# A change to a kernel

A Trainium2 kernel in raw Bass. Each change is traced through the code before it is run; then its result is given, and at the end why.

## The inputs

The reference program's inputs, by name, type and shape:

~~~text
x: float32 [6250, 128]
src: int32 [106250]
dst: int32 [106250]
edge_weight: float32 [106250]
L0_gnn_W1: float32 [257, 128]
L0_gnn_b1: float32 [128]
L0_gnn_W2: float32 [128, 128]
L0_gnn_b2: float32 [128]
L0_gnn_U1: float32 [256, 128]
L0_gnn_c1: float32 [128]
L0_gnn_U2: float32 [128, 128]
L0_gnn_c2: float32 [128]
L1_gnn_factors: float32 [6250, 128]
L1_gnn_Wm: float32 [256, 128]
L1_gnn_bm: float32 [128]
L1_gnn_Wc: float32 [256, 128]
L1_gnn_bc: float32 [128]
L2_gnn_W: float32 [4, 128, 32]
L2_gnn_a_l: float32 [4, 32]
L2_gnn_a_r: float32 [4, 32]
L3_gnn_W_in: float32 [2, 128, 128]
L3_gnn_W_out: float32 [2, 128, 128]
~~~

## The kernel

This version passes the check below. Parts that the changes do not touch are left out, as marked.

~~~python
from contextlib import ExitStack
import concourse.bass as bass
from concourse import mybir
P = 128
E = 106250
N = 6250
F = 128
HEADS = 4
HID = F // HEADS
EB = 512
CT = EB // P
NB = -(-E // EB)
NB += -NB % CT
EP = NB * EB
T = EP // P
TC = -(-T // P)
TL = T - (TC - 1) * P
NG = -(-N // EB)
NT = NG * CT
NP = NT * P
SLOTS = 4
STRETCH = 8
assert NB % (2 * STRETCH) == 0 and STRETCH * CT * 4 == P
BIG = 3.0e38
FAR = 1.0e6
LN_EPS = 1e-5
ALU = mybir.AluOpType
ACT = mybir.ActivationFunctionType
F32 = mybir.dt.float32
BF16 = mybir.dt.bfloat16
I32 = mybir.dt.int32
# ... lines 32 to 36 left out
        for lag, f in pieces:
# ... lines 38 to 46 left out
                    f(r + d // unroll if d // unroll else r, d % unroll)
    for i in range(main, n + last):
        alone(i)
def gnn_program(nc, a, out):
    ctx = ExitStack()
    def sb(name, shape, dt=F32):
        return ctx.enter_context(nc.sbuf_tensor(name, shape, dt))
    def ps(name):
        return ctx.enter_context(nc.psum_tensor(name, [P, EB], F32))
    def sem(name):
        return ctx.enter_context(nc.semaphore(name))
    def dram(name, shape, dt=F32):
        return nc.dram_tensor(name, shape, dt, kind="Internal").ap()
    with ctx:
# ... lines 61 to 67 left out
        send_d = dram("sender_table", [NP, F])
        factor_d = dram("factor_table", [NP, F])
        att_d = dram("attention_table", [NP, F + HEADS])
        scan_d = dram("scan_rows", [EP, F])
        att_scan_d = dram("attention_scan_rows", [EP, F + HEADS])
        ident = sb("ident", [P, P])
        x_nm = sb("x_nm", [P, NT, F])
        xT = sb("xT", [P, NP])
        src_cols = sb("src_cols", [P, T], I32)
# ... lines 77 to 82 left out
        eps = sb("eps", [P, 1])
# ... lines 84 to 89 left out
        w_in = sb("w_in", [P, 2, F]); w_out = sb("w_out", [P, 2, F])
        idx = [sb(f"idx{s}", [P, CT], I32) for s in range(2 * STRETCH)]
        scatter_idx = [sb(f"scatter_idx{s}", [P, CT], I32) for s in range(2)]
        gath_all = sb("gath", [P, 2 * STRETCH, CT, F + HEADS])
        gath = [gath_all[:, s, :, :] for s in range(2 * STRETCH)]
        recv = [sb(f"recv{s}", [P, CT, F]) for s in range(SLOTS)]
        meta = [sb(f"meta{s}", [P, 3, EB], BF16) for s in range(SLOTS)]
        rows = [sb(f"rows{s}", [P, CT, F + HEADS]) for s in range(SLOTS)]
        same = [sb(f"same{s}", [P, CT, P]) for s in range(2)]
        hid = [sb(f"hid{s}", [P, EB]) for s in range(2)]
        scan = [sb(f"scan{s}", [P, EB]) for s in range(2)]
        den = [sb(f"den{s}", [P, EB]) for s in range(2)]
        RT = STRETCH * CT
        NS = NB // STRETCH
        over_head = sb("over_head", [P, RT * P])
        tile_of = sb("tile_of", [P, RT]); head_of = sb("head_of", [P, HEADS]); head_ofT = sb("head_ofT", [HEADS, P])
        bar_c = sb("bar_c", [P, NS, P], BF16); first_c = sb("first_c", [P, NS, P], BF16); last_bar = sb("last_bar", [HEADS, T], BF16)
        small = sb("small", [P, 16, P])
        em, weight_em, sum_em, factor_c = ([small[:, 4 * b + i, :] for b in range(2)] for i in range(4))
        max_in, below_c, drop_c, weight_c, sum_in, left_c, sum_c = (small[:, 8 + i, :] for i in range(7))
        wrow = [small[0:1, 4 * s:4 * s + 4, :].rearrange("p a b -> p (a b)") for s in range(SLOTS)]
        max_c = sb("max_c", [P, P + 1])
# ... lines 112 to 114 left out
        stats = sb("stats", [P, CT, 6]); mv = [sb(f"mv{s}", [P, CT, 2]) for s in range(2)]; std = [sb(f"std{s}", [P, CT]) for s in range(2)]; rstd = sb("rstd", [P, CT])
        head_sum = sb("head_sum", [P, CT * HEADS])
        bank = [ps(f"bank{k}") for k in range(8)]
        agg, aggT, y_nm, prod = recv[0:2], scan, recv[2:4], [sb(f"prod{s}", [P, EB]) for s in range(2)]
        xT_new, recv_o = den, same
        firsts = x_new
        v_done = sem("v_done")
        a_done = sem("a_done")
        node_got = [sem(f"node_got{s}") for s in range(2)]
# ... lines 124 to 154 left out
        out_done = sem("out_done")
# ... lines 156 to 167 left out
        e_back = sem("e_back"); e_back_free = sem("e_back_free")
        e_rows = sem("e_rows")
        stored = [sem(f"stored{s}") for s in range(SLOTS)]
        t_gathered = [sem(f"t_gathered{s}") for s in range(2 * STRETCH)]
        t_idx = sem("t_idx"); t_gath_free = sem("t_gath_free")
        t_marks = sem("t_marks")
        t_er = sem("t_er"); t_er_free = sem("t_er_free")
        t_cb_free = sem("t_cb_free")
        t_em = sem("t_em"); t_last = sem("t_last"); t_carry = sem("t_carry"); t_dlast = sem("t_dlast"); t_dcarry = sem("t_dcarry")
        t_sum = sem("t_sum"); t_weighted = sem("t_weighted")
        t_scoreT = sem("t_scoreT"); t_lastT = sem("t_lastT"); t_carryT = sem("t_carryT"); t_dlastT = sem("t_dlastT")
        t_dcarryT = sem("t_dcarryT")
        t_sumT = sem("t_sumT")
        t_below = sem("t_below"); t_exp_v = sem("t_exp_v")
        t_exp_p = sem("t_exp_p")
        e_idx_free = sem("e_idx_free")
        def part(q, s, unroll, n):
            lo = q * (unroll * n) + s * n
            return slice(lo, lo + n) if isinstance(q, int) else bass.ds(lo, n)
        with ExitStack() as pctx:
            def psb(name, shape, dt=F32):
                return pctx.enter_context(nc.sbuf_tensor(name, shape, dt))
# ... lines 190 to 206 left out
            node_i = psb("node_i", [P, NT], I32)
# ... lines 208 to 215 left out
            start_t = psb("start_t", [NT, P])
            end_t = psb("end_t", [NT, P])
            found = xT[:, :].rearrange("p (t k) -> p t k", k=P)
            filled = sem("prep_filled"); zeroed = sem("prep_zeroed"); zero_ready = sem("prep_zero_ready")
            loaded = sem("prep_loaded"); ident_done = sem("ident_done")
            marked = sem("prep_marked"); written = sem("prep_written"); turned = sem("prep_turned")
            rows_f_ready = sem("prep_rows_f_ready"); p_done = sem("p_done"); turn_free = sem("prep_turn_free")
            dst_written = sem("prep_dst_written"); lasts_in = sem("prep_lasts_in"); tiles_ready = sem("prep_tiles_ready")
            found_in = sem("prep_found_in"); start_ready = sem("prep_start_ready"); start_out = sem("prep_start_out")
            start_written = sem("prep_start_written"); end_in = sem("prep_end_in"); back_ready = sem("prep_back_ready")
            weights_in = sem("weights_in"); heads_ready = sem("prep_heads_ready"); dst_ready = sem("prep_dst_ready"); scores_ready = sem("prep_scores_ready")
            wm_in = sem("wm_in"); fac_in = [sem(f"fac_in{s}") for s in range(SLOTS)]
            fac_last = same[0]; fac_last_ready = sem("fac_last_ready")
            fac_turned = sem("fac_turned"); fac_tab = sem("fac_tab")
            facT = sem("facT"); fac_bank_free = sem("fac_bank_free")
            fac_stored = [sem(f"fac_stored{s}") for s in range(2)]
            full = (TC - 1) * P
            rest = E // P - full
            left = E % P
            with nc.Block() as block:
                @block.sync
                def _(sp):
# ... lines 238 to 283 left out
                            sp.dma_start(meta_d[m, at].rearrange("(p k) -> p k", k=P), r[0:n, c, :]).then_inc(written, 16)
                    sp.dma_start(weight_d[0:1, E:EP], zeros[0:1, 0:EP - E]).then_inc(written, 16)
                    sp.dma_start(weight_d[0, 0:E].rearrange("(p k) -> p k", k=1250), a["edge_weight"].rearrange("(p k) -> p k", k=1250)).then_inc(written, 16)
                    sp.wait_ge(start_out, 1)
                    sp.sem_inc(start_out, -1)
                    sp.dma_start(start_d[0, 0:NP].rearrange("(t p) -> t p", p=P), start_t[:, :]).then_inc(start_written, 16)
                    sp.dma_start(start_d[0:1, NP:NP + P], tail[:, :]).then_inc(start_written, 16)
# ... lines 291 to 303 left out
                    sp.dma_start(x_nm[0:N - whole * P, whole, :], a["x"][whole * P:N, :]).then_inc(n_load, 16)
                    sp.wait_ge(n_load, 32)
                    sp.sem_inc(n_load, -32)
                    for free, n in ((n_gath_free, 2), (n_agg_free, 2), (n_rows_free, 2), (n_x_bank_free, 1), (n_bank_free[7], 1), (n_bank_free[5], 1), (n_bank_free[3], 1),
                                    (e_gath_free, SLOTS), (e_recv_free, SLOTS), (e_meta_free, SLOTS), (e_same_free, 2),
                                    (e_pre_free, 2), (e_hid_free, 2), (e_msg_free, 2), (e_scan_free, 2), (e_back_free, 2),
                                    (t_er_free, 1), (t_cb_free, 1), (t_gath_free, 2 * STRETCH)):
# ... lines 311 to 357 left out
                def _(pool):
# ... lines 359 to 363 left out
                    pool.memset(eps[:, :], LN_EPS).then_inc(p_done, 1)
                    pool.memset(over_head[:, :], 0.0).then_inc(p_done, 1)
                    pool.memset(tail[:, :], float(EP)).then_inc(p_done, 1)
                    pool.iota(node_i[:, :], pattern=[[P, NT]], base=0, channel_multiplier=1).then_inc(p_done, 1)
                    pool.wait_ge(p_done, 7)
                    pool.sem_inc(p_done, -7)
                    pool.sem_inc(filled, 1)
                    pool.affine_select(out=ident[:, :], in_=ident[:, :], compare_op=ALU.not_equal, fill=1.0, base=0,
                                       pattern=[[-1, P]], channel_multiplier=1).then_inc(ident_done, 1)
                    pool.affine_select(out=over_head[:, :], in_=over_head[:, :], compare_op=ALU.not_equal, fill=1.0, base=0,
                                       pattern=[[-1, RT * HEADS], [0, HID]], channel_multiplier=1).then_inc(ident_done, 1)
                    last_row = pool.to_reg(T - 1)
                    pool.wait_ge(tiles_ready, 1)
                    pool.sem_inc(tiles_ready, -1)
                    for t in range(NT):
# ... lines 379 to 382 left out
                def _(v):
# ... lines 384 to 396 left out
                    chain(v.memset(max_carry[:, :], 0.0))
                    chain(v.memset(sum_carry[:, :], 0.0))
                    v.wait_ge(loaded, 16 * (6 + TC))
                    v.tensor_copy(dst_f[:, :, :], dst_r[:, :, :]).then_inc(v_done, 1)
                    v.tensor_copy(prev_f[:, :], prev_r[:, :]).then_inc(v_done, 1)
                    v.tensor_copy(first_dst[:, :], dst_r[:, :, 0]).then_inc(v_done, 1)
                    v.tensor_copy(node_f[:, :], node_i[:, :]).then_inc(v_done, 1)
                    v.wait_ge(v_done, 4)
                    v.sem_inc(v_done, -4)
                    v.sem_inc(dst_ready, 1)
                    v.tensor_tensor(goes[:, :, 1:P], dst_f[:, :, 1:P], dst_f[:, :, 0:P - 1], ALU.is_equal).then_inc(v_done, 1)
                    v.tensor_tensor(goes[:, :, 0], dst_f[:, :, 0], prev_f[:, :], ALU.is_equal).then_inc(v_done, 1)
# ... lines 409 to 415 left out
                    v.wait_ge(v_done, TC)
                    v.sem_inc(v_done, -TC)
                    chain(v.tensor_copy(rank_b[:, :, :], rank_f[:, :, :]))
                    chain(v.tensor_scalar(begins[:, :, :], rank_f[:, :, :], 0.0, None, ALU.is_equal))
                    chain(v.tensor_tensor(begins[:, :, :], begins[:, :, :], goes[:, :, 0:1].to_broadcast([P, TC, P]), ALU.mult))
                    chain(v.tensor_scalar(first_b[:, :, :], begins[:, :, :], -1.0, BIG, ALU.add, ALU.mult))
                    v.sem_inc(marked, 1)
# ... lines 423 to 435 left out
                    v.wait_ge(turned, 1)
                    v.sem_inc(turned, -1)
                    chain(v.tensor_copy(head_ofT[:, :], bank[4][0:HEADS, 0:P]))
                    v.wait_ge(weights_in, 16 * 18)
                    for m, w in enumerate((al, ar)):
                        by_head = w[:, :].rearrange("p (h d) -> p h d", h=HEADS)
                        chain(v.tensor_tensor(by_head, by_head, wh[:, :, :], ALU.mult))
                        chain(v.reduce_sum(w_score[:, m, :], by_head, mybir.AxisListType.X))
                    v.sem_inc(scores_ready, 1)
                    v.wait_ge(lasts_in, 16)
                    v.sem_inc(v_done, 1)
                    with v.Fori(0, NT // 2) as q:
                        for u in range(2):
                            v.wait_ge(v_done, 1)
# ... lines 450 to 470 left out
                    v.sem_inc(turned, -1)
                    chain(v.tensor_copy(start_t[:, :], bank[2][0:NT, 0:P]))
                    v.sem_inc(start_out, 1)
                    v.wait_ge(turned, 1)
                    v.sem_inc(turned, -1)
                    chain(v.tensor_copy(end_f[:, :], bank[3][:, 0:NT]))
                    chain(v.tensor_tensor(lone[:, :], end_f[:, :], start_f[:, :], ALU.subtract))
# ... lines 478 to 487 left out
                def _(pe):
# ... lines 489 to 497 left out
                    pe.wait_ge(heads_ready, 1)
                    pe.sem_inc(heads_ready, -1)
                    pe.transpose(bank[4][0:HEADS, 0:P], head_of[:, :], ident[:, :]).then_inc(turned, 1)
                    pe.wait_ge(wm_in, 16)
                    pe.sem_inc(wm_in, -16)
                    def turn(q, s):
                        pe.wait_ge(fac_in[s], 16)
# ... lines 505 to 519 left out
                    pe.sem_inc(start_ready, -1)
                    pe.transpose(bank[2][0:NT, 0:P], start_f[:, :], ident[:, :]).then_inc(turned, 1)
                    pe.wait_ge(end_in, 16)
                    pe.sem_inc(end_in, -16)
                    pe.transpose(bank[3][:, 0:NT], end_t[:, :], ident[0:NT, 0:NT]).then_inc(turned, 1)
                    pe.wait_ge(turn_free, 2)
                    pe.sem_inc(turn_free, -2)
        started = {"node": 0, "scatter": 0, "firsts": 0, "edge": 0}
        def node_phase(k):
            gathers = 1 <= k <= 5
            dense = k in (1, 2, 4, 5)
# ... lines 531 to 1000 left out
        def attention_phase():
            U, SB = 2 * STRETCH, STRETCH
            fac_ps, wv_ps, back_ps, er_ps, cb = bank[0:2], bank[2:4], bank[4:6], bank[6], bank[7]
            R = SB * CT
# ... lines 1005 to 1266 left out
                        v.sem_inc(e_hid_free, 1)
                        v.sem_inc(e_scan, 1)
                    steps(v, NB, U, (9, weigh), (10, add_up), (0, same_receiver), (1, scores), (1, stretch))
        node_phase(0)
        for k in range(1, 6):
            if k == 3:
                attention_phase()
            else:
                edge_phase(k)
            if k <= 3:
                started["firsts"] += TC
            node_phase(k)
_INS = ['x', 'src', 'dst', 'edge_weight', 'L0_gnn_W1', 'L0_gnn_b1', 'L0_gnn_W2', 'L0_gnn_b2', 'L0_gnn_U1', 'L0_gnn_c1',
        'L0_gnn_U2', 'L0_gnn_c2', 'L1_gnn_factors', 'L1_gnn_Wm', 'L1_gnn_bm', 'L1_gnn_Wc', 'L1_gnn_bc', 'L2_gnn_W',
        'L2_gnn_a_l', 'L2_gnn_a_r', 'L3_gnn_W_in', 'L3_gnn_W_out']
def kernel(**inputs):
# ... lines 1283 to 1288 left out
    for name in _INS:
        array = _np.ascontiguousarray(inputs[name])
        arrays[f"in_{name}_dram"] = array
        args[name] = nc.dram_tensor(f"in_{name}_dram", array.shape, _mybir.dt.from_np(array.dtype), kind="ExternalInput").ap()
    out = nc.dram_tensor("out_0_dram", (N, F), F32, kind="ExternalOutput").ap()
# ... lines 1294 to 1297 left out
~~~

## The check

Each version is built for the chip and then run in the instruction-level simulator with its race detector on. The run must end, and the outputs must be finite and agree with the reference within bounds. A version can fail by a data race, a semaphore race, a deadlock, NaN or inf, wrong values, a read of memory that it has not written, or a refusal by the build. The simulator fills memory that was never written with NaN and refuses most reads of bytes that still belong to an earlier tile. The race detector takes semaphore waits and drains, with what follows from them, as order. Queue order serves between TensorE's matmuls and transposes, except in the row-tile case below; on another engine it does not order a compute instruction's write after an earlier compute instruction's read, whatever the distance. It also counts as data races, when nothing orders them, two engines on one PSUM bank and 32-partition quadrant, reads included; two matmuls from different row tiles of one tiling mode into one bank and quadrant; and two Pool instructions in which different Q7 cores both read or both write the same 16 partitions, the cores being counted from each operand's start partition. A wait on an engine's compute instruction covers its earlier compute instructions. Most reads of SBUF or PSUM bytes last written under another tensor's name are refused, padding included.

## Change 1, to the kernel above

~~~diff
--- before.py
+++ after.py
@@ -20,6 +20,8 @@
 NP = NT * P
 SLOTS = 4
 STRETCH = 8
+PAIR = 2 * P
+RING = 8
 assert NB % (2 * STRETCH) == 0 and STRETCH * CT * 4 == P
 BIG = 3.0e38
 FAR = 1.0e6
@@ -47,6 +49,11 @@
                     f(r + d // unroll if d // unroll else r, d % unroll)
     for i in range(main, n + last):
         alone(i)
+def straight(n, unroll, *pieces):
+    for i in range(n + max(lag for lag, _ in pieces)):
+        for lag, f in pieces:
+            if 0 <= i - lag < n:
+                f((i - lag) // unroll, (i - lag) % unroll)
 def gnn_program(nc, a, out):
     ctx = ExitStack()
     def sb(name, shape, dt=F32):
@@ -69,6 +76,10 @@
         factor_d = dram("factor_table", [NP, F])
         att_d = dram("attention_table", [NP, F + HEADS])
         scan_d = dram("scan_rows", [EP, F])
+        pair_rank_d = dram("pair_rank", [P, T])
+        pair_base_d = dram("pair_base", [1, T], I32)
+        node_rank_d = dram("node_rank", [1, NP])
+        node_share_d = dram("node_share", [1, NP])
         att_scan_d = dram("attention_scan_rows", [EP, F + HEADS])
         ident = sb("ident", [P, P])
         x_nm = sb("x_nm", [P, NT, F])
@@ -101,10 +112,18 @@
         den = [sb(f"den{s}", [P, EB]) for s in range(2)]
         RT = STRETCH * CT
         NS = NB // STRETCH
-        over_head = sb("over_head", [P, RT * P])
+        total = sb("total", [P, NP])
+        over_head = total[:, 0:RT * P]
+        bar_c = total[:, RT * P:RT * P + NS * P // 2].bitcast(BF16).rearrange("p (b e) -> p b e", e=P)
         tile_of = sb("tile_of", [P, RT]); head_of = sb("head_of", [P, HEADS]); head_ofT = sb("head_ofT", [HEADS, P])
-        bar_c = sb("bar_c", [P, NS, P], BF16); first_c = sb("first_c", [P, NS, P], BF16); last_bar = sb("last_bar", [HEADS, T], BF16)
+        first_flat = sb("first_c", [P, NS * P // 2]); last_flat = sb("last_bar", [HEADS, T // 2])
+        first_c = first_flat[:, :].bitcast(BF16).rearrange("p (b e) -> p b e", e=P)
+        last_bar = last_flat[:, :].bitcast(BF16)
+        pair_rank = first_flat[:, 0:T]
+        pair_base = last_flat[0:1, :].bitcast(I32)
+        column_no = sb("column_no", [P, PAIR]); row_no = sb("row_no", [P, 1]); tile_rank = sb("tile_rank", [1, NT], I32)
         small = sb("small", [P, 16, P])
+        hot = [small[:, 8 * s:8 * s + 8, :].rearrange("p (c j) e -> p c (j e)", c=CT) for s in range(2)]
         em, weight_em, sum_em, factor_c = ([small[:, 4 * b + i, :] for b in range(2)] for i in range(4))
         max_in, below_c, drop_c, weight_c, sum_in, left_c, sum_c = (small[:, 8 + i, :] for i in range(7))
         wrow = [small[0:1, 4 * s:4 * s + 4, :].rearrange("p a b -> p (a b)") for s in range(SLOTS)]
@@ -117,6 +136,8 @@
         bank = [ps(f"bank{k}") for k in range(8)]
         agg, aggT, y_nm, prod = recv[0:2], scan, recv[2:4], [sb(f"prod{s}", [P, EB]) for s in range(2)]
         xT_new, recv_o = den, same
+        node_rank, node_share, share = den, prod, hid
+        window, product_r = recv[0:2], scan
         firsts = x_new
         v_done = sem("v_done")
         a_done = sem("a_done")
@@ -168,18 +189,8 @@
         e_back = sem("e_back"); e_back_free = sem("e_back_free")
         e_rows = sem("e_rows")
         stored = [sem(f"stored{s}") for s in range(SLOTS)]
-        t_gathered = [sem(f"t_gathered{s}") for s in range(2 * STRETCH)]
-        t_idx = sem("t_idx"); t_gath_free = sem("t_gath_free")
-        t_marks = sem("t_marks")
-        t_er = sem("t_er"); t_er_free = sem("t_er_free")
-        t_cb_free = sem("t_cb_free")
-        t_em = sem("t_em"); t_last = sem("t_last"); t_carry = sem("t_carry"); t_dlast = sem("t_dlast"); t_dcarry = sem("t_dcarry")
-        t_sum = sem("t_sum"); t_weighted = sem("t_weighted")
-        t_scoreT = sem("t_scoreT"); t_lastT = sem("t_lastT"); t_carryT = sem("t_carryT"); t_dlastT = sem("t_dlastT")
-        t_dcarryT = sem("t_dcarryT")
-        t_sumT = sem("t_sumT")
-        t_below = sem("t_below"); t_exp_v = sem("t_exp_v")
-        t_exp_p = sem("t_exp_p")
+        ranks_out = sem("ranks_out")
+        t_er_free = sem("t_er_free"); t_cb_free = sem("t_cb_free"); t_gath_free = sem("t_gath_free")
         e_idx_free = sem("e_idx_free")
         def part(q, s, unroll, n):
             lo = q * (unroll * n) + s * n
@@ -216,19 +227,32 @@
             start_t = psb("start_t", [NT, P])
             end_t = psb("end_t", [NT, P])
             found = xT[:, :].rearrange("p (t k) -> p t k", k=P)
-            filled = sem("prep_filled"); zeroed = sem("prep_zeroed"); zero_ready = sem("prep_zero_ready")
-            loaded = sem("prep_loaded"); ident_done = sem("ident_done")
-            marked = sem("prep_marked"); written = sem("prep_written"); turned = sem("prep_turned")
-            rows_f_ready = sem("prep_rows_f_ready"); p_done = sem("p_done"); turn_free = sem("prep_turn_free")
-            dst_written = sem("prep_dst_written"); lasts_in = sem("prep_lasts_in"); tiles_ready = sem("prep_tiles_ready")
-            found_in = sem("prep_found_in"); start_ready = sem("prep_start_ready"); start_out = sem("prep_start_out")
-            start_written = sem("prep_start_written"); end_in = sem("prep_end_in"); back_ready = sem("prep_back_ready")
-            weights_in = sem("weights_in"); heads_ready = sem("prep_heads_ready"); dst_ready = sem("prep_dst_ready"); scores_ready = sem("prep_scores_ready")
-            wm_in = sem("wm_in"); fac_in = [sem(f"fac_in{s}") for s in range(SLOTS)]
-            fac_last = same[0]; fac_last_ready = sem("fac_last_ready")
-            fac_turned = sem("fac_turned"); fac_tab = sem("fac_tab")
-            facT = sem("facT"); fac_bank_free = sem("fac_bank_free")
-            fac_stored = [sem(f"fac_stored{s}") for s in range(2)]
+            def psem(name):
+                return pctx.enter_context(nc.semaphore(name))
+            below, ones, even_of = (den[0][:, i * P:(i + 1) * P] for i in range(3))
+            starts, count, base_f, offset = (psb(name, [P, TC]) for name in ("starts", "count", "base_f", "offset"))
+            base_i = psb("base_i", [P, TC], I32)
+            column_i = carve("x", [PAIR], I32)
+            pair_f = carve("x", [TC, P])
+            there, within, part_of = (prod[0][0:NT, i * P:(i + 1) * P] for i in range(3))
+            here = psb("here", [NT, 1])
+            filled = psem("prep_filled"); zeroed = psem("prep_zeroed"); zero_ready = psem("prep_zero_ready")
+            loaded = psem("prep_loaded"); ident_done = sem("ident_done")
+            marked = psem("prep_marked"); written = psem("prep_written"); turned = psem("prep_turned")
+            rows_f_ready = psem("prep_rows_f_ready"); p_done = psem("p_done"); turn_free = psem("prep_turn_free")
+            dst_written = psem("prep_dst_written"); lasts_in = psem("prep_lasts_in"); tiles_ready = psem("prep_tiles_ready")
+            found_in = sem("prep_found_in"); start_ready = psem("prep_start_ready"); start_out = psem("prep_start_out")
+            start_written = psem("prep_start_written"); end_in = sem("prep_end_in"); back_ready = psem("prep_back_ready")
+            weights_in = psem("weights_in"); heads_ready = psem("prep_heads_ready"); dst_ready = psem("prep_dst_ready"); scores_ready = psem("prep_scores_ready")
+            wm_in = psem("wm_in"); fac_in = [psem(f"fac_in{s}") for s in range(SLOTS)]
+            fac_last = same[0]; fac_last_ready = psem("fac_last_ready")
+            fac_turned = psem("fac_turned"); fac_tab = psem("fac_tab")
+            facT = psem("facT"); fac_bank_free = psem("fac_bank_free")
+            fac_stored = [psem(f"fac_stored{s}") for s in range(2)]
+            base_sums = psem("prep_base_sums"); base_wanted = psem("prep_base_wanted"); base_even = psem("prep_base_even"); base_known = psem("prep_base_known")
+            pairs_ready = psem("prep_pairs_ready"); pairs_turned = psem("prep_pairs_turned"); pairs_free = psem("prep_pairs_free"); pairs_out = psem("prep_pairs_out")
+            base_out = psem("prep_base_out"); ranks_known = psem("prep_ranks_known"); tile_sums = psem("prep_tile_sums"); ranks_ready = psem("prep_ranks_ready")
+            below_done = psem("prep_below_done")
             full = (TC - 1) * P
             rest = E // P - full
             left = E % P
@@ -284,6 +308,15 @@
                             sp.dma_start(meta_d[m, at].rearrange("(p k) -> p k", k=P), r[0:n, c, :]).then_inc(written, 16)
                     sp.dma_start(weight_d[0:1, E:EP], zeros[0:1, 0:EP - E]).then_inc(written, 16)
                     sp.dma_start(weight_d[0, 0:E].rearrange("(p k) -> p k", k=1250), a["edge_weight"].rearrange("(p k) -> p k", k=1250)).then_inc(written, 16)
+                    sp.wait_ge(base_out, 1)
+                    sp.sem_inc(base_out, -1)
+                    with nc.allow_non_contiguous_dma("one word of each tile"):
+                        for c in range(TC):
+                            n = P if c < TC - 1 else TL
+                            sp.dma_start(pair_base_d[0, c * P:c * P + n].rearrange("(p o) -> p o", o=1), base_i[0:n, c:c + 1]).then_inc(ranks_out, 16)
+                    sp.wait_ge(pairs_out, 1)
+                    sp.sem_inc(pairs_out, -1)
+                    sp.dma_start(pair_rank_d[:, :], pair_rank).then_inc(ranks_out, 16)
                     sp.wait_ge(start_out, 1)
                     sp.sem_inc(start_out, -1)
                     sp.dma_start(start_d[0, 0:NP].rearrange("(t p) -> t p", p=P), start_t[:, :]).then_inc(start_written, 16)
@@ -304,6 +337,12 @@
                     sp.dma_start(x_nm[0:N - whole * P, whole, :], a["x"][whole * P:N, :]).then_inc(n_load, 16)
                     sp.wait_ge(n_load, 32)
                     sp.sem_inc(n_load, -32)
+                    sp.wait_ge(ranks_ready, 1)
+                    sp.sem_inc(ranks_ready, -1)
+                    sp.dma_start(node_rank_d[0, :].rearrange("(t p) -> t p", p=P), within).then_inc(ranks_out, 16)
+                    sp.dma_start(node_share_d[0, :].rearrange("(t p) -> t p", p=P), part_of).then_inc(ranks_out, 16)
+                    sp.wait_ge(ranks_out, 16 * (TC + 3))
+                    sp.sem_inc(ranks_out, -16 * (TC + 3))
                     for free, n in ((n_gath_free, 2), (n_agg_free, 2), (n_rows_free, 2), (n_x_bank_free, 1), (n_bank_free[7], 1), (n_bank_free[5], 1), (n_bank_free[3], 1),
                                     (e_gath_free, SLOTS), (e_recv_free, SLOTS), (e_meta_free, SLOTS), (e_same_free, 2),
                                     (e_pre_free, 2), (e_hid_free, 2), (e_msg_free, 2), (e_scan_free, 2), (e_back_free, 2),
@@ -364,14 +403,19 @@
                     pool.memset(eps[:, :], LN_EPS).then_inc(p_done, 1)
                     pool.memset(over_head[:, :], 0.0).then_inc(p_done, 1)
                     pool.memset(tail[:, :], float(EP)).then_inc(p_done, 1)
+                    pool.memset(below, 1.0).then_inc(p_done, 1)
+                    pool.memset(ones, 1.0).then_inc(p_done, 1)
+                    pool.iota(column_i, pattern=[[1, PAIR]], base=0, channel_multiplier=0).then_inc(p_done, 1)
                     pool.iota(node_i[:, :], pattern=[[P, NT]], base=0, channel_multiplier=1).then_inc(p_done, 1)
-                    pool.wait_ge(p_done, 7)
-                    pool.sem_inc(p_done, -7)
+                    pool.wait_ge(p_done, 10)
+                    pool.sem_inc(p_done, -10)
                     pool.sem_inc(filled, 1)
                     pool.affine_select(out=ident[:, :], in_=ident[:, :], compare_op=ALU.not_equal, fill=1.0, base=0,
                                        pattern=[[-1, P]], channel_multiplier=1).then_inc(ident_done, 1)
                     pool.affine_select(out=over_head[:, :], in_=over_head[:, :], compare_op=ALU.not_equal, fill=1.0, base=0,
                                        pattern=[[-1, RT * HEADS], [0, HID]], channel_multiplier=1).then_inc(ident_done, 1)
+                    pool.affine_select(out=below, in_=below, compare_op=ALU.is_gt, fill=0.0, base=0,
+                                       pattern=[[1, P]], channel_multiplier=-1).then_inc(below_done, 1)
                     last_row = pool.to_reg(T - 1)
                     pool.wait_ge(tiles_ready, 1)
                     pool.sem_inc(tiles_ready, -1)
@@ -397,12 +441,15 @@
                     chain(v.memset(max_carry[:, :], 0.0))
                     chain(v.memset(sum_carry[:, :], 0.0))
                     v.wait_ge(loaded, 16 * (6 + TC))
+                    v.sem_inc(loaded, -16 * (6 + TC))
                     v.tensor_copy(dst_f[:, :, :], dst_r[:, :, :]).then_inc(v_done, 1)
                     v.tensor_copy(prev_f[:, :], prev_r[:, :]).then_inc(v_done, 1)
                     v.tensor_copy(first_dst[:, :], dst_r[:, :, 0]).then_inc(v_done, 1)
                     v.tensor_copy(node_f[:, :], node_i[:, :]).then_inc(v_done, 1)
-                    v.wait_ge(v_done, 4)
-                    v.sem_inc(v_done, -4)
+                    v.tensor_copy(row_no[:, :], node_i[:, 0:1]).then_inc(v_done, 1)
+                    v.tensor_copy(column_no[:, :], column_i).then_inc(v_done, 1)
+                    v.wait_ge(v_done, 6)
+                    v.sem_inc(v_done, -6)
                     v.sem_inc(dst_ready, 1)
                     v.tensor_tensor(goes[:, :, 1:P], dst_f[:, :, 1:P], dst_f[:, :, 0:P - 1], ALU.is_equal).then_inc(v_done, 1)
                     v.tensor_tensor(goes[:, :, 0], dst_f[:, :, 0], prev_f[:, :], ALU.is_equal).then_inc(v_done, 1)
@@ -416,6 +463,8 @@
                     v.wait_ge(v_done, TC)
                     v.sem_inc(v_done, -TC)
                     chain(v.tensor_copy(rank_b[:, :, :], rank_f[:, :, :]))
+                    chain(v.tensor_scalar(starts[:, :], goes[:, :, 0], -1.0, 1.0, ALU.mult, ALU.add))
+                    chain(v.tensor_tensor(count[:, :], rank_f[:, :, P - 1], starts[:, :], ALU.add))
                     chain(v.tensor_scalar(begins[:, :, :], rank_f[:, :, :], 0.0, None, ALU.is_equal))
                     chain(v.tensor_tensor(begins[:, :, :], begins[:, :, :], goes[:, :, 0:1].to_broadcast([P, TC, P]), ALU.mult))
                     chain(v.tensor_scalar(first_b[:, :, :], begins[:, :, :], -1.0, BIG, ALU.add, ALU.mult))
@@ -436,6 +485,36 @@
                     v.wait_ge(turned, 1)
                     v.sem_inc(turned, -1)
                     chain(v.tensor_copy(head_ofT[:, :], bank[4][0:HEADS, 0:P]))
+                    ident_pairs = ident[:, :].rearrange("p (m j) -> p m j", j=2)[:, :, 0:1]
+                    chain(v.tensor_copy(even_of.rearrange("p (m j) -> p m j", j=2), ident_pairs.to_broadcast([P, P // 2, 2])))
+                    v.sem_inc(base_wanted, 1)
+                    v.wait_ge(base_sums, 1)
+                    v.sem_inc(base_sums, -1)
+                    chain(v.tensor_copy(offset[:, :], bank[4][:, 264:264 + TC]))
+                    chain(v.tensor_tensor_scan(base_f[:, :], offset[:, :], offset[:, :], 0.0, ALU.add, ALU.max))
+                    chain(v.tensor_tensor(base_f[:, :], base_f[:, :], offset[:, :], ALU.subtract))
+                    chain(v.tensor_tensor(base_f[:, :], base_f[:, :], bank[4][:, 256:256 + TC], ALU.add))
+                    chain(v.scalar_tensor_tensor(base_f[:, :], base_f[:, :], -1.0, starts[:, :], ALU.add, ALU.add))
+                    v.sem_inc(base_known, 1)
+                    chain(v.tensor_copy(base_i[:, :], base_f[:, :]))
+                    v.sem_inc(base_out, 1)
+                    v.wait_ge(base_even, 1)
+                    v.sem_inc(base_even, -1)
+                    chain(v.tensor_tensor(offset[:, :], base_f[:, :], bank[4][:, 272:272 + TC], ALU.subtract))
+                    chain(v.tensor_tensor(pair_f[:, :, :], rank_f[:, :, :], offset[:, :].unsqueeze(2).to_broadcast([P, TC, P]), ALU.add))
+                    v.sem_inc(pairs_ready, 1)
+                    for c in range(TC):
+                        n = P if c < TC - 1 else TL
+                        v.wait_ge(pairs_turned, 1)
+                        v.sem_inc(pairs_turned, -1)
+                        ins = v.tensor_copy(pair_rank[:, c * P:c * P + n], bank[c % 2][:, 0:n])
+                        if c < TC - 2:
+                            ins.then_inc(pairs_free, 1)
+                        else:
+                            ins.then_inc(v_done, 1)
+                    v.wait_ge(v_done, 2)
+                    v.sem_inc(v_done, -2)
+                    v.sem_inc(pairs_out, 1)
                     v.wait_ge(weights_in, 16 * 18)
                     for m, w in enumerate((al, ar)):
                         by_head = w[:, :].rearrange("p (h d) -> p h d", h=HEADS)
@@ -443,6 +522,7 @@
                         chain(v.reduce_sum(w_score[:, m, :], by_head, mybir.AxisListType.X))
                     v.sem_inc(scores_ready, 1)
                     v.wait_ge(lasts_in, 16)
+                    v.sem_inc(lasts_in, -16)
                     v.sem_inc(v_done, 1)
                     with v.Fori(0, NT // 2) as q:
                         for u in range(2):
@@ -471,6 +551,20 @@
                     v.sem_inc(turned, -1)
                     chain(v.tensor_copy(start_t[:, :], bank[2][0:NT, 0:P]))
                     v.sem_inc(start_out, 1)
+                    v.wait_ge(end_in, 16)
+                    chain(v.tensor_tensor(part_of, end_t[:, :], start_t[:, :], ALU.subtract))
+                    chain(v.tensor_scalar(there, part_of, 1.0, None, ALU.min))
+                    chain(v.tensor_scalar(part_of, part_of, 1.0, None, ALU.max))
+                    chain(v.reciprocal(part_of, part_of))
+                    chain(v.tensor_tensor(part_of, part_of, there, ALU.mult))
+                    chain(v.tensor_tensor_scan(within, there, there, 0.0, ALU.add, ALU.max))
+                    chain(v.tensor_copy(here[:, :], within[:, P - 1:P]))
+                    chain(v.tensor_tensor(within, within, there, ALU.subtract))
+                    v.sem_inc(ranks_known, 1)
+                    v.sem_inc(ranks_ready, 1)
+                    v.wait_ge(tile_sums, 1)
+                    v.sem_inc(tile_sums, -1)
+                    chain(v.tensor_copy(tile_rank[:, :], bank[2][0:1, 256:256 + NT]))
                     v.wait_ge(turned, 1)
                     v.sem_inc(turned, -1)
                     chain(v.tensor_copy(end_f[:, :], bank[3][:, 0:NT]))
@@ -498,6 +592,22 @@
                     pe.wait_ge(heads_ready, 1)
                     pe.sem_inc(heads_ready, -1)
                     pe.transpose(bank[4][0:HEADS, 0:P], head_of[:, :], ident[:, :]).then_inc(turned, 1)
+                    pe.wait_ge(below_done, 1)
+                    pe.sem_inc(below_done, -1)
+                    pe.wait_ge(base_wanted, 1)
+                    pe.sem_inc(base_wanted, -1)
+                    pe.matmul(bank[4][:, 256:256 + TC], below, count[:, :], start=True, stop=True)
+                    pe.matmul(bank[4][:, 264:264 + TC], ones, count[:, :], start=True, stop=True).then_inc(base_sums, 1)
+                    pe.wait_ge(base_known, 1)
+                    pe.sem_inc(base_known, -1)
+                    pe.matmul(bank[4][:, 272:272 + TC], even_of, base_f[:, :], start=True, stop=True).then_inc(base_even, 1)
+                    pe.wait_ge(pairs_ready, 1)
+                    pe.sem_inc(pairs_ready, -1)
+                    for c in range(TC):
+                        if c >= 2:
+                            pe.wait_ge(pairs_free, 1)
+                            pe.sem_inc(pairs_free, -1)
+                        pe.transpose(bank[c % 2][:, 0:P], pair_f[:, c, :], ident[:, :]).then_inc(pairs_turned, 1)
                     pe.wait_ge(wm_in, 16)
                     pe.sem_inc(wm_in, -16)
                     def turn(q, s):
@@ -520,10 +630,32 @@
                     pe.sem_inc(start_ready, -1)
                     pe.transpose(bank[2][0:NT, 0:P], start_f[:, :], ident[:, :]).then_inc(turned, 1)
                     pe.wait_ge(end_in, 16)
-                    pe.sem_inc(end_in, -16)
                     pe.transpose(bank[3][:, 0:NT], end_t[:, :], ident[0:NT, 0:NT]).then_inc(turned, 1)
+                    pe.wait_ge(ranks_known, 1)
+                    pe.sem_inc(ranks_known, -1)
+                    pe.matmul(bank[2][0:1, 256:256 + NT], here[:, :], below[0:NT, 0:NT], start=True, stop=True).then_inc(tile_sums, 1)
                     pe.wait_ge(turn_free, 2)
                     pe.sem_inc(turn_free, -2)
+        t_gathered = [sem(f"t_gathered{s}") for s in range(2 * STRETCH)]
+        t_idx = sem("t_idx")
+        t_marks = sem("t_marks")
+        t_er = sem("t_er")
+        t_em = sem("t_em")
+        t_last = sem("t_last")
+        t_carry = sem("t_carry")
+        t_dlast = sem("t_dlast")
+        t_dcarry = sem("t_dcarry")
+        t_sum = sem("t_sum")
+        t_weighted = sem("t_weighted")
+        t_scoreT = sem("t_scoreT")
+        t_lastT = sem("t_lastT")
+        t_carryT = sem("t_carryT")
+        t_dlastT = sem("t_dlastT")
+        t_dcarryT = sem("t_dcarryT")
+        t_sumT = sem("t_sumT")
+        t_below = sem("t_below")
+        t_exp_v = sem("t_exp_v")
+        t_exp_p = sem("t_exp_p")
         started = {"node": 0, "scatter": 0, "firsts": 0, "edge": 0}
         def node_phase(k):
             gathers = 1 <= k <= 5
@@ -1267,15 +1399,252 @@
                         v.sem_inc(e_hid_free, 1)
                         v.sem_inc(e_scan, 1)
                     steps(v, NB, U, (9, weigh), (10, add_up), (0, same_receiver), (1, scores), (1, stretch))
+        m_gathered = [sem(f"m_gathered{s}") for s in range(RING)]
+        m_idx = sem("m_idx"); m_landed = sem("m_landed"); m_marks = sem("m_marks")
+        m_hot = sem("m_hot"); m_sum = sem("m_sum"); m_bank_free = sem("m_bank_free")
+        g_rank_in = [sem(f"g_rank_in{s}") for s in range(2)]; g_rank_free = sem("g_rank_free")
+        g_share = sem("g_share"); g_share_free = sem("g_share_free"); g_window = sem("g_window"); g_window_free = sem("g_window_free")
+        g_product_ps = sem("g_product_ps"); g_product_free = sem("g_product_free"); g_product = sem("g_product")
+        g_rows_ps = sem("g_rows_ps"); g_rows_free = sem("g_rows_free")
+        g_hid_ps = sem("g_hid_ps"); g_hid_free = sem("g_hid_free")
+        g_var = sem("g_var"); g_std = sem("g_std"); g_out = sem("g_out"); g_stored = [sem(f"g_stored{s}") for s in range(2)]
+        def mean_sweep(k):
+            with nc.Block() as block:
+                @block.gpsimd
+                def _(pool):
+                    last_row = pool.to_reg(NP - 1)
+                    def gather(q, s):
+                        pool.wait_ge(m_idx, 1)
+                        pool.sem_inc(m_idx, -1)
+                        for c in range(CT):
+                            pool.indirect_dma_start(out=gath[s][:, c, 0:F], out_offset=None, in_=send_d[:, :],
+                                                    in_offset=bass.IndirectOffsetOnAxis(ap=idx[s][:, c:c + 1], axis=0),
+                                                    bounds_check=last_row, oob_is_err=False).then_inc(m_gathered[s], 16)
+                    steps(pool, NB, RING, (0, gather))
+                @block.sync
+                def _(sp):
+                    if k == 4:
+                        sp.dma_start(pair_rank, pair_rank_d[:, :]).then_inc(m_marks, 16)
+                        with nc.allow_non_contiguous_dma("one word of each pair"):
+                            sp.dma_start(pair_base, pair_base_d[:, :].rearrange("o (t j) -> o t j", j=2)[:, :, 0]).then_inc(m_marks, 16)
+                @block.scalar
+                def _(act):
+                    def landed(q, s):
+                        act.wait_ge(m_landed, 1)
+                        act.sem_inc(m_landed, -1)
+                    def indices(q, s):
+                        act.activation(idx[s][:, :], src_cols[:, part(q, s, RING, CT)], ACT.Copy).then_inc(m_idx, 1)
+                    steps(act, NB, RING, (RING, landed), (0, indices))
+                @block.tensor
+                def _(pe):
+                    def add_rows(q, s):
+                        pe.wait_ge(m_hot, 1)
+                        pe.sem_inc(m_hot, -1)
+                        pe.wait_ge(m_bank_free, 1)
+                        pe.sem_inc(m_bank_free, -1)
+                        pe.wait_ge(m_gathered[s], (q + 1) * (16 * CT) + 16 * CT * (NB // RING) * (k - 4))
+                        for c in range(CT):
+                            at = slice(c // 2 * PAIR, (c // 2 + 1) * PAIR)
+                            ins = pe.matmul(bank[s % 4][:, at], gath[s][:, c, 0:F], hot[s % 2][:, c, :], start=c % 2 == 0, stop=c % 2 == 1)
+                        ins.then_inc(m_sum, 1)
+                    steps(pe, NB, RING, (0, add_rows))
+                @block.vector
+                def _(v):
+                    def chain(ins):
+                        ins.then_inc(v_done, 1)
+                        v.wait_ge(v_done, 1)
+                        v.sem_inc(v_done, -1)
+                    if k == 4:
+                        v.wait_ge(m_marks, 32)
+                    v.sem_inc(m_bank_free, 4)
+                    chain(v.memset(total[:, :], 0.0))
+                    def one_hot(q, s):
+                        v.tensor_tensor(hot[s % 2], column_no[:, :].unsqueeze(1).to_broadcast([P, CT, PAIR]),
+                                        pair_rank[:, part(q, s, RING, CT)].unsqueeze(2).to_broadcast([P, CT, PAIR]), ALU.is_equal).then_inc(m_hot, 1)
+                    def add_up(q, s):
+                        at = [v.value_load(pair_base[0:1, part(q, 2 * s + j, 2 * RING, 1)], min_val=0, max_val=N) for j in range(2)]
+                        v.wait_ge(m_sum, 1)
+                        v.sem_inc(m_sum, -1)
+                        v.sem_inc(m_landed, 1)
+                        for j in range(2):
+                            to = total[:, bass.ds(at[j], PAIR)]
+                            chain(v.tensor_tensor(to, to, bank[s % 4][:, j * PAIR:(j + 1) * PAIR], ALU.add))
+                        v.sem_inc(m_bank_free, 1)
+                    steps(v, NB, RING, (2, add_up), (0, one_hot))
+                    v.wait_ge(m_bank_free, 4)
+                    v.sem_inc(m_bank_free, -4)
+        def mean_phase(k):
+            wx, wa = (w_in[:, 0, :], w_in[:, 1, :]) if k == 4 else (w_out[:, 0, :], w_out[:, 1, :])
+            product_ps, rows_ps, hid_ps = bank[0:2], bank[2:4], bank[4:6]
+            whole = N // P
+            with nc.Block() as block:
+                @block.sync
+                def _(sp):
+                    sp.sem_inc(g_rank_free, 2)
+                    def load(q, s):
+                        sp.wait_ge(g_rank_free, 1)
+                        sp.sem_inc(g_rank_free, -1)
+                        sp.dma_start(node_rank[s][:, :], node_rank_d[0, part(q, s, 2, EB)].partition_broadcast(P)).then_inc(g_rank_in[s], 16)
+                        sp.dma_start(node_share[s][:, :], node_share_d[0, part(q, s, 2, EB)].partition_broadcast(P)).then_inc(g_rank_in[s], 16)
+                    def store(q, s):
+                        sp.wait_ge(g_out, 1)
+                        sp.sem_inc(g_out, -1)
+                        if k == 4:
+                            sp.dma_start(send_d[part(q, s, 2, EB), :].rearrange("(t p) f -> p t f", p=P), y_nm[s][:, :, :]).then_inc(g_stored[s], 16)
+                        elif isinstance(q, int) and q * 2 + s == NG - 1:
+                            sp.dma_start(out[whole * P:N, :], x_nm[0:N - whole * P, whole, :]).then_inc(out_done, 16)
+                        else:
+                            sp.dma_start(out[part(q, s, 2, EB), :].rearrange("(t p) f -> p t f", p=P), x_nm[:, part(q, s, 2, CT), :]).then_inc(out_done, 16)
+                    straight(NG, 2, (0, load), (3, store))
+                    sp.wait_ge(g_rank_free, 2)
+                    sp.sem_inc(g_rank_free, -2)
+                    if k == 5:
+                        sp.wait_ge(out_done, 16 * NG)
+                @block.scalar
+                def _(act):
+                    def chain(ins):
+                        ins.then_inc(a_done, 1)
+                        act.wait_ge(a_done, 1)
+                        act.sem_inc(a_done, -1)
+                    def take_window(q, s):
+                        at = [act.value_load(tile_rank[0:1, part(q, CT * s + c, 2 * CT, 1)], min_val=0, max_val=N + 1) for c in range(CT)]
+                        act.wait_ge(g_window_free, 1)
+                        act.sem_inc(g_window_free, -1)
+                        for c in range(CT):
+                            act.activation(window[s][:, c, :], total[:, bass.ds(at[c], P)], ACT.Copy).then_inc(a_done, 1)
+                        act.wait_ge(a_done, CT)
+                        act.sem_inc(a_done, -CT)
+                        act.sem_inc(g_window, 1)
+                    def keep_product(q, s):
+                        act.wait_ge(g_product_ps, 1)
+                        act.sem_inc(g_product_ps, -1)
+                        act.sem_inc(g_window_free, 1)
+                        act.wait_ge(g_product_free, 1)
+                        act.sem_inc(g_product_free, -1)
+                        act.activation(product_r[s][:, :], product_ps[s][:, :], ACT.Copy).then_inc(g_product, 1)
+                    def hidden(q, s):
+                        act.wait_ge(g_hid_ps, 1)
+                        act.sem_inc(g_hid_ps, -1)
+                        act.sem_inc(g_product_free, 1)
+                        act.sem_inc(g_share_free, 1)
+                        chain(act.activation(xT[:, part(q, s, 2, EB)], hid_ps[s][:, :], ACT.Relu))
+                        act.sem_inc(g_hid_free, 1)
+                    def deviation(q, s):
+                        act.wait_ge(g_var, CT)
+                        act.sem_inc(g_var, -CT)
+                        act.activation(std[s][:, :], mv[s][:, :, 1], ACT.Sqrt, bias=eps[:, 0:1]).then_inc(g_std, 1)
+                    act.sem_inc(g_window_free, 2)
+                    act.sem_inc(g_product_free, 2)
+                    act.sem_inc(g_hid_free, 2)
+                    straight(NG, 2, (3, hidden if k == 4 else deviation), (1, keep_product), (0, take_window))
+                    act.wait_ge(g_window_free, 2)
+                    act.sem_inc(g_window_free, -2)
+                    act.wait_ge(g_product_free, 2)
+                    act.sem_inc(g_product_free, -2)
+                    act.wait_ge(g_hid_free, 2)
+                    act.sem_inc(g_hid_free, -2)
+                @block.tensor
+                def _(pe):
+                    def by_rank(q, s):
+                        pe.wait_ge(g_window, 1)
+                        pe.sem_inc(g_window, -1)
+                        for c in range(CT):
+                            ins = pe.matmul(product_ps[s][:, c * P:(c + 1) * P], window[s][:, c, :], wa, start=True, stop=True)
+                        ins.then_inc(g_product_ps, 1)
+                    def by_node(q, s):
+                        pe.wait_ge(g_product, 1)
+                        pe.sem_inc(g_product, -1)
+                        pe.wait_ge(g_share, 1)
+                        pe.sem_inc(g_share, -1)
+                        pe.wait_ge(g_rows_free, 1)
+                        pe.sem_inc(g_rows_free, -1)
+                        for c in range(CT):
+                            at = slice(c * P, (c + 1) * P)
+                            pe.matmul(rows_ps[s][:, at], xT[:, part(q, CT * s + c, 2 * CT, P)], wx, start=True, stop=False)
+                            ins = pe.matmul(rows_ps[s][:, at], share[s][:, at], product_r[s][:, at], start=False, stop=True)
+                        ins.then_inc(g_rows_ps, 1)
+                        if k == 5:
+                            return
+                        pe.wait_ge(g_hid_free, 1)
+                        pe.sem_inc(g_hid_free, -1)
+                        pe.matmul(hid_ps[s][:, :], wx, xT[:, part(q, s, 2, EB)], start=True, stop=False)
+                        for c in range(CT):
+                            at = slice(c * P, (c + 1) * P)
+                            ins = pe.matmul(hid_ps[s][:, at], product_r[s][:, at], share[s][:, at], start=False, stop=c == CT - 1)
+                        ins.then_inc(g_hid_ps, 1)
+                    straight(NG, 2, (1, by_node), (0, by_rank))
+                @block.vector
+                def _(v):
+                    def chain(ins, n=1):
+                        ins.then_inc(v_done, 1)
+                        v.wait_ge(v_done, n)
+                        v.sem_inc(v_done, -n)
+                    def shares(q, s):
+                        v.wait_ge(g_rank_in[s], 32)
+                        v.sem_inc(g_rank_in[s], -32)
+                        if k == 4 and 2 * q + s >= 2:
+                            v.wait_ge(g_share_free, 1)
+                            v.sem_inc(g_share_free, -1)
+                        chain(v.scalar_tensor_tensor(share[s][:, :], node_rank[s][:, :], row_no[:, 0:1], node_share[s][:, :], ALU.is_equal, ALU.mult))
+                        v.sem_inc(g_share, 1)
+                        v.sem_inc(g_rank_free, 1)
+                    def rows_of(s):
+                        return rows_ps[s][:, :].rearrange("p (t f) -> p t f", f=F)
+                    def table(q, s):
+                        if not (isinstance(q, int) and q == 0):
+                            v.wait_ge(g_stored[s], 16)
+                            v.sem_inc(g_stored[s], -16)
+                        v.wait_ge(g_rows_ps, 1)
+                        v.sem_inc(g_rows_ps, -1)
+                        chain(v.tensor_scalar(y_nm[s][:, :, :], rows_of(s), 0.0, None, ALU.max))
+                        v.sem_inc(g_rows_free, 1)
+                        v.sem_inc(g_out, 1)
+                    def update(q, s):
+                        y = y_nm[s][:, :, :]
+                        v.wait_ge(g_rows_ps, 1)
+                        v.sem_inc(g_rows_ps, -1)
+                        chain(v.tensor_tensor(y, x_nm[:, part(q, s, 2, CT), :], rows_of(s), ALU.add))
+                        v.sem_inc(g_rows_free, 1)
+                        v.sem_inc(g_product_free, 1)
+                        for c in range(CT):
+                            v.bn_stats(stats[:, c, :], y[:, c, :]).then_inc(v_done, 1)
+                        v.wait_ge(v_done, CT)
+                        v.sem_inc(v_done, -CT)
+                        for c in range(CT):
+                            v.bn_aggr(mv[s][:, c, :], stats[:, c, :]).then_inc(g_var, 1)
+                    def normalize(q, s):
+                        v.wait_ge(g_std, 1)
+                        v.sem_inc(g_std, -1)
+                        chain(v.reciprocal(rstd[:, :], std[s][:, :]))
+                        for c in range(CT):
+                            v.tensor_scalar(x_nm[:, part(q, CT * s + c, 2 * CT, 1), :], y_nm[s][:, c:c + 1, :], mv[s][:, c, 0:1], rstd[:, c:c + 1],
+                                            ALU.subtract, ALU.mult).then_inc(v_done, 1)
+                        v.wait_ge(v_done, CT)
+                        v.sem_inc(v_done, -CT)
+                        v.sem_inc(g_out, 1)
+                    v.sem_inc(g_rows_free, 2)
+                    if k == 4:
+                        straight(NG, 2, (2, table), (0, shares))
+                        v.wait_ge(g_share_free, 2)
+                        v.sem_inc(g_share_free, -2)
+                        for s in range(2):
+                            v.wait_ge(g_stored[s], 16)
+                            v.sem_inc(g_stored[s], -16)
+                    else:
+                        straight(NG, 2, (3, normalize), (2, update), (0, shares))
+                    v.wait_ge(g_rows_free, 2)
+                    v.sem_inc(g_rows_free, -2)
         node_phase(0)
-        for k in range(1, 6):
+        for k in range(1, 4):
             if k == 3:
                 attention_phase()
             else:
                 edge_phase(k)
-            if k <= 3:
-                started["firsts"] += TC
+            started["firsts"] += TC
             node_phase(k)
+        for k in (4, 5):
+            mean_sweep(k)
+            mean_phase(k)
 _INS = ['x', 'src', 'dst', 'edge_weight', 'L0_gnn_W1', 'L0_gnn_b1', 'L0_gnn_W2', 'L0_gnn_b2', 'L0_gnn_U1', 'L0_gnn_c1',
         'L0_gnn_U2', 'L0_gnn_c2', 'L1_gnn_factors', 'L1_gnn_Wm', 'L1_gnn_bm', 'L1_gnn_Wc', 'L1_gnn_bc', 'L2_gnn_W',
         'L2_gnn_a_l', 'L2_gnn_a_r', 'L3_gnn_W_in', 'L3_gnn_W_out']
~~~

### Trace

1. Hunks in order.
   - Constants PAIR=256 and RING=8; helper `straight`, fully unrolled.
   - Four DRAM tables.
   - `total` [128,6656] now holds `over_head` and `bar_c`; `first_flat` holds `first_c` and `pair_rank`; `last_flat` holds `last_bar` and `pair_base`. New `column_no`, `row_no`, `tile_rank`; `hot` aliases `small`.
   - Aliases `node_rank`=den, `node_share`=prod, `share`=hid, `window`=recv[0:2], `product_r`=scan.
   - t_ semaphores move after the preparation; preparation semaphores become `psem`, released there; `ranks_out` is added.
   - Preparation: pair ranks (banks 4, 0, 1), node ranks (bank 2), DMAs to the tables.
   - `mean_sweep` and `mean_phase` replace edge and node phases 4 and 5.

2. Sizes. NB=208, T=832, TC=7, TL=64, NG=13, NT=52, NP=6656, NS=26. `over_head` takes columns 0:4096 and `bar_c` 1664 more, ending at 5760 of 6656. `pair_rank` needs 832 of 1664 words; `pair_base` needs 416 of 416. `hot` is 4×256 per half of `small`. SBUF grows by 26624-16384-6656 = 3584 B, plus about 1.3 KB. Hidden allocations prevent a total.

3. Are semaphores over the limit? Original: A+33 preparation+35 t_. New: A+1+max(46, 35+33=68), so the peak rises by one. A itself is not printed.

4. Can a released `psem` still be non-zero? New ones: `base_sums`, `base_wanted`, `base_known`, `base_even`, `pairs_ready`, `pairs_turned`, `pairs_out`, `base_out`, `ranks_known`, `ranks_ready`, `tile_sums` and `below_done` each have a matching decrement. `pairs_free`: five increments (c=0..4), five decrements (c=2..6). `loaded` and `lasts_in` gain clears; `ident_done`, `found_in`, `end_in` stay permanent. `weights_in` is a `psem` whose printed wait, `v.wait_ge(weights_in, 16 * 18)`, shows no clear. A clear could stand in the omitted ends of the blocks, and whether a released semaphore is reset is not shown. This stays an open risk, not a finding.

5. Pool additions: seven plus three increments matches `wait_ge(p_done, 10)`. `below` keeps i-p>0, hence p<i. `below_done` on the last select also covers the memset of `ones`.

6. Base arithmetic. `count = rank_f[P-1] + starts` is the number of runs starting in a tile. The `below` matmul gives the prefix within a column, the `ones` matmul column totals; scan minus self is exclusive. `base = prefix - 1 + starts`: a first tile with starts=1 gets 0, a continuing tile prefix-1. `even_of` copies identity column 2m to 2m and 2m+1, so bank 4 columns 272.. hold the even tile's base and offset is 0 for even tiles. A pair spans at most 256 ranks, matching `column_no`.

7. Bank 4 conflicts. `base_wanted` follows the chained read of `head_ofT`; the second matmul's start clears bits but not data at 256:263; the matmul at 272 waits `base_known`, after the vector reads. Closed by those semaphores.

8. Pair transposes use banks 0 and 1. c=2 waits for the copy of c=0, and so on. The copies for c=5 and 6 count on `v_done` only; does a later PE write to banks 0/1 wait for them? The next PE instructions are in `turn` and lines 505-519, which are left out. Not decidable; a secondary risk. `pairs_out` follows `v_done`≥2, covering all copies, before SP reads `pair_rank`.

9. Node ranks. `part_of` is the reciprocal of max(degree,1) times presence; `within` is an exclusive scan; `here` is the tile total. The matmul [52,1] by `below[0:52,0:52]` writes [1,52] in bank 2 after `start_t` was copied and `ranks_known` raised. SP waits `ranks_out` 16*(7+1+2)=16*(TC+3). Agreement. SP waits on `base_out` and `pairs_out`, which V raises before `start_out` without needing a later SP DMA in the printed lines.

10. Sweep, first trips. V: block 0's one-hot into hot[0], block 1's into hot[1]; at i=2 `add_up(0)` waits `m_sum` before one_hot(2) rewrites hot[0]. PE decrements `m_bank_free` from 4, so bank i%4 is rewritten only after add_up(i-4). In a bank, c=0,1 finish columns 0:256 before the start on c=2 clears bits; c=3 accumulates on c=2. Correct under the zero-region rule in the Trainium skill's PSUM page.

11. Gather ring. At i=8 ACT waits `m_landed`, raised after `m_sum` of block 0; so idx[0]'s DMAs have landed and gath[0] has been consumed. One slot's round is four DMAs, 64; PE waits (q+1)*64, plus 64*26 for k=5. The last is 26*64=1664, then 3328. Full counts only, with no other round in flight on that semaphore, as the DMA page requires.

12. `total` windows. Base ≤6250, plus 256 is 6506 <6656; pair index 16q+2s+j equals 2i+j. The memset and each add are chained, so overlapping windows j=0 and j=1 are ordered. Final `m_bank_free` is 4+208-208=4, then cleared. Values loaded on V follow `m_marks`≥32.

13. Phase algebra. window[f,rank] times wa gives product[rank,out]; share[rank,node] is nonzero where row equals the node's rank. Both rows and hid add x·wx. Each rows slice closes before the next start; hid starts all 512 columns once, then adds four slices. Absent nodes have share 0, and `total` is zeroed or summed.

14. k=4 progress. PE: by_rank(0); by_node(0), by_rank(1); by_node(1), by_rank(2). ACT i=1: keep(0), take(1); i=3: hidden(0), keep(2), take(3). V i=2: table(0), then shares(2), waiting `g_share_free` from hidden(0). hidden(0) needs only by_node(0). SP load(3) needs shares(1), store(0) needs table(0). No cycle. product_r reuse: keep(2) uses the third `g_product_free`, raised by hidden(0). hidden writes xT after its block's PE reads. End counts: share_free 13-11=2, product_free 2, hid_free 2, rank_free 2; stored 7 against 6+1, and 6 against 5+1.

15. k=5. Does `stats` get rewritten while bn_aggr reads it? At i=3 normalize(0) waits `g_std`, which follows four `g_var` increments, before update(1). Closed. `mv`, `rstd` and `y_nm` rest on the same wait or `v_done`≥CT; ScalarE rewrites `std` only after its own wait on `g_var`, whose increments come after VectorE's read of it. shares(i) follows update(i-2), whose `g_rows_ps` proves PE finished with that share. Output block 12 writes rows 6144:6250 from 106 partitions; `out_done` reaches 208.

16. Operand legality: the adds read one PSUM tensor each, GpSimd touches none, and all PSUM writes come from PE in fp32. Padding values of src and dst and the carve capacity are left out. The many loaded registers in `straight` (52 per phase on ACT) are a builder matter on which the Trainium skill is silent.

17. Weighing. No fault follows from printed lines. The riskiest new access is the add into `total[:, bass.ds(at[j], PAIR)]`, closed by the chained adds and the bound 6506<6656. Residual risks are an uncleared `weights_in`, the last pair-bank copies, and space or register limits. The forecast is a pass.

Verdict before the run: it passes the check (chance of passing: 63 in 100).

### Result

The version passed the check. It also gave the right result on a Trainium2 chip.

## Why change 1 passed

A near version failed with a data race:

~~~text
RaceCondition: Single-core race (core 0)
WRITE(hid0) without proper synchronization with prior op READ(hid0) which is PE instruction #10624, but this WRITE is only synchronized with PE instructions through #10622.
Prior Instruction I-17821 :  PE Matmult out=[dt.float32@bank4_set:[[512, 128], [1, 128]]] in=[dt.float32@hid0_set:[[512, 128], [1, 128]], dt.float32@scan0_set:[[512, 128], [1, 128]]] start_tensor_calc=False stop_tensor_calc=False tile_size=(128, 128) tile_position=(0, 0) 
[cut]
~~~

From that version to this one (the hunks that bear on the fault; 2 others are left out):

~~~diff
--- before.py
+++ after.py
@@ -1404,5 +1404,5 @@
         m_hot = sem("m_hot"); m_sum = sem("m_sum"); m_bank_free = sem("m_bank_free")
         g_rank_in = [sem(f"g_rank_in{s}") for s in range(2)]; g_rank_free = sem("g_rank_free")
-        g_share = sem("g_share"); g_window = sem("g_window"); g_window_free = sem("g_window_free")
+        g_share = sem("g_share"); g_share_free = sem("g_share_free"); g_window = sem("g_window"); g_window_free = sem("g_window_free")
         g_product_ps = sem("g_product_ps"); g_product_free = sem("g_product_free"); g_product = sem("g_product")
         g_rows_ps = sem("g_rows_ps"); g_rows_free = sem("g_rows_free")
@@ -1524,4 +1526,6 @@
                         act.wait_ge(g_hid_ps, 1)
                         act.sem_inc(g_hid_ps, -1)
+                        act.sem_inc(g_product_free, 1)
+                        act.sem_inc(g_share_free, 1)
                         chain(act.activation(xT[:, part(q, s, 2, EB)], hid_ps[s][:, :], ACT.Relu))
                         act.sem_inc(g_hid_free, 1)
@@ -1579,4 +1583,7 @@
                         v.wait_ge(g_rank_in[s], 32)
                         v.sem_inc(g_rank_in[s], -32)
+                        if k == 4 and 2 * q + s >= 2:
+                            v.wait_ge(g_share_free, 1)
+                            v.sem_inc(g_share_free, -1)
                         chain(v.scalar_tensor_tensor(share[s][:, :], node_rank[s][:, :], row_no[:, 0:1], node_share[s][:, :], ALU.is_equal, ALU.mult))
                         v.sem_inc(g_share, 1)
@@ -1592,5 +1599,4 @@
                         chain(v.tensor_scalar(y_nm[s][:, :, :], rows_of(s), 0.0, None, ALU.max))
                         v.sem_inc(g_rows_free, 1)
-                        v.sem_inc(g_product_free, 1)
                         v.sem_inc(g_out, 1)
                     def update(q, s):
~~~

The tightest reuse is `share[s]`, alias of `hid[s]`. At k=4 `by_node` reads it twice: in the rows matmuls, whose last one raises `g_rows_ps`, and then in the hid matmuls into `bank[4:6]`, whose last one raises `g_hid_ps`. `table(0)` waits only for `g_rows_ps`, so it does not cover the second reads before `shares(2)` rewrites the buffer. `hidden` waits for `g_hid_ps`, then runs `act.sem_inc(g_share_free, 1)`, and `shares` waits for it from the third block on.

The near version lacked that semaphore. Its message names the pair's reader: a matmul into bank4 from hid0 and scan0, #10624, while the write of hid0 was ordered only through #10622. Likely #10622 is the last rows matmul and #10624 the first hid matmul that reads `share`. The writer is not printed; it is likely `shares`.

`product_r` (`scan`) is read by the same hid matmuls, and the return of `g_product_free` moved from `table` to `hidden` too; no run shows a race on it, and in the printed order `hidden(0)`, with its wait for `g_hid_ps`, already precedes `keep(2)` on the scalar queue. At k=5 `by_node` returns after the rows, so `g_rows_ps` covers every read and no extra wait is needed.

The deciding rule is in the message and the check's terms: a wait on an engine's compute instruction covers its earlier compute instructions, not its later ones.

The trace in hindsight. The forecast was right, though its reasons covered the main risk only in part. Step 14 found `shares(2)` waiting for `g_share_free` from `hidden(0)`, but used it for the cycle test; it never asked which PE reads of `share` that wait covers, and step 17 named the add into `total` instead.

False in step 14: "hidden(0) needs only by_node(0)". On the scalar queue `keep(1)` and `take(2)` precede it, and `keep(1)` needs `by_rank(1)`; no cycle results, since PE issues `by_rank(1)` right after `by_node(0)`.

Steps 2, 3, 4, 8 and 16 left doubts on unprinted lines. The pass settles semaphore count, space, registers and `weights_in` for this build, and shows no race on the pair banks.

To carry over. When a consumer reads one buffer in two successive matmul groups with separate completion semaphores, check that the buffer's next writer waits, directly or through another engine, for the later group and not just the first.
